# A change to a kernel

A Trainium2 kernel in raw Bass. Each change is traced through the code before it is run; then its result is given, and at the end why.

## The inputs

The reference program's inputs, by name, type and shape:

~~~text
x: float32 [16, 128, 256]
ctx_2048: float32 [16, 128, 256]
L0_attn_Wq: float32 [256, 256]
L0_attn_bq: float32 [256]
L0_attn_Wk: float32 [256, 256]
L0_attn_bk: float32 [256]
L0_attn_Wv: float32 [256, 256]
L0_attn_bv: float32 [256]
L0_attn_Wo: float32 [256, 256]
L0_attn_bo: float32 [256]
L0_attn_Wi: float32 [256, 1]
L0_attn_bi: float32 [1]
L0_xattn_ssm_kernel: float32 [16, 256]
L0_xattn_D: float32 [16]
L0_ffn_gate_w: float32 [16, 256]
L0_ffn_w1: bfloat16 [16, 176, 256]
L0_ffn_w2: bfloat16 [16, 256, 176]
L0_ffn_w3: bfloat16 [16, 176, 256]
L0_ffn_sw1: bfloat16 [352, 256]
L0_ffn_sw2: bfloat16 [256, 352]
L0_ffn_sw3: bfloat16 [352, 256]
~~~

## The kernel

This version passes the check below. Parts that the changes do not touch are left out, as marked.

~~~python
from contextlib import ExitStack
import concourse.bass as bass
# ... lines 3 to 8 stand in the diff
P = 128
B, S, D = 16, 128, 256
C = D // P
NH, HD = 16, 16
KEEP = 32
GROUPS = NH // 4
# ... lines 15 to 17 left out
HEADS, HEAD = 16, 8
DIAG = HEAD // 2 + 1
WRAP = HEAD + DIAG - 1
BH = B // 2
E, TOP, I = 16, 2, 176
KI = I // 2
SI = 2 * I
SP_ = [(0, P), (P, P), (2 * P, SI - 2 * P)]
NB = B * TOP
NT = NB + E - 1
ROWS = DIAG + 2 * 3
BY_PE = 5
C_ID, C_TRI, C_IOTA, C_HM, C_ONES, C_STRI = 0, 128, 256, 288, 296, 424
# ... lines 31 to 37 stand in the diff
            return ctx.enter_context(nc.sbuf_tensor(name, shape, dt))
        def ps(name, shape, dt=F32):
            return ctx.enter_context(nc.psum_tensor(name, shape, dt))
        def sem(name):
            return ctx.enter_context(nc.semaphore(name))
        cst = sb("cst", [P, C_W])
# ... lines 44 to 46 left out
        ident = cst[:, C_ID:C_ID + P]
        tri = cst[:, C_TRI:C_TRI + P]
        iota = cst[:, C_IOTA:C_IOTA + KEEP]
        headmask = cst[:, C_HM:C_HM + 8]
        roomy = sb("roomy", [P, E * 2 * D])
        wq, wk, wv, wo = (roomy[:, k * C * D:(k + 1) * C * D].rearrange("p (c n) -> p c n", c=C) for k in range(4))
# ... lines 53 to 59 stand in the diff
        chosenT = sb("chosenT", [B, P])
        chosen = sb("chosen", [P, B])
        place = sb("place", [P, B])
# ... lines 63 to 65 left out
        xbo = [sb(f"xbo{j}", [P, D]) for j in range(2)]
        qT = [sb(f"qT{j}", [P, C, S]) for j in range(2)]
# ... lines 68 to 73 left out
        probs = sb("probs", [P, GROUPS, S])
        den = sb("den", [P, NH])
        rec = sb("rec", [P, NH])
        attn = sb("attn", [P, D])
        attnT = sb("attnT", [P, C, S])
        res = [sb(f"res{j}", [P, D]) for j in range(2)]
# ... lines 80 to 83 left out
        x1r = [sb(f"x1r{j}", [P, D]) for j in range(2)]
        x1q = roomy[:, 4 * C * D:4 * C * D + HEADS * C * B * WRAP].rearrange(
            "p (h c b w) -> p h c b w", h=HEADS, c=C, b=B)
        kerp = sb("kerp", [HEADS, 2 * D])
        skipc = sb("skipc", [HEADS, 1])
        ctxr = [sb(f"ctxr{j}", [P, C, B, WRAP]) for j in range(2)]
        toe = [sb(f"toe{j}", [P, 2 * P]) for j in range(2)]
        NKV, NPR = BH * DIAG * HEAD, BH * ROWS * HEAD
        room = sb("room", [P, 2 * C * (NKV + NPR)])
        kv = [room[:, j * C * NKV:(j + 1) * C * NKV].rearrange("p (c b d i) -> p c b d i", c=C, b=BH, d=DIAG)
              for j in range(2)]
        prod = [room[:, 2 * C * NKV + j * C * NPR:2 * C * NKV + (j + 1) * C * NPR].rearrange(
# ... lines 96 to 101 left out
        conv = [shared_room[:, j * D:(j + 1) * D].rearrange("p (c f b i) -> p c f b i", c=C, f=2, b=BH) for j in range(2)]
        part = [sb(f"part{j}", [P, C, 2, BH, HEAD]) for j in range(2)]
        x1s = [sb(f"x1s{j}", [P, D]) for j in range(2)]
        res2 = [sb(f"res2{j}", [P, D]) for j in range(2)]
        x2r = [sb(f"x2r{j}", [P, D]) for j in range(2)]
        used = [0]
        def late(*shape):
            names = "abc"[:len(shape)]
            size = 1
            for d in shape:
                size *= d
            part = room[:, used[0]:used[0] + size]
            used[0] += size
            if len(shape) == 1:
                return part
            return part.rearrange(f"p ({' '.join(names)}) -> p {' '.join(names)}", **dict(zip(names[1:], shape[1:])))
        gw = sb("gw", [P, C, E])
        w13s = sb("w13s", [P, C, E, 2 * I])
# ... lines 120 to 133 stand in the diff
        slot = late(NB, E)
        over = late(E, 16)
        tiles = sb("tiles", [P, E])
# ... lines 137 to 168 stand in the diff
        p_qs = ps("p_qs", [P, 2, 512])
        p_q = p_qs[:, 0, :].rearrange("p (c s) -> p c s", c=C)
        p_s = p_qs[:, 1, :]
# ... lines 172 to 181 left out
        p_logit = p_o[:, 2 * P:2 * P + E]
# ... lines 183 to 185 left out
        p_a, p_b = p_kv[:, 0:SI], p_q[:, :, :].rearrange("p c s -> p (c s)")[:, 0:SI]
# ... lines 187 to 189 left out
        p_ab = [p_kv[:, 0:SI], p_q[:, :, :].rearrange("p c s -> p (c s)")[:, 0:SI]]
# ... lines 191 to 197 left out
        cst_in = sem("cst_in")
        w_in = sem("w_in")
        xall_in = sem("xall_in")
# ... lines 201 to 262 left out
        logit_done = sem("logit_done")
        logit_ready = sem("logit_ready")
        ffn_in = sem("ffn_in")
        zero_ready = sem("zero_ready")
        xsd_zeroed = sem("xsd_zeroed")
# ... lines 268 to 272 left out
        scattered = sem("scattered")
# ... lines 274 to 281 left out
        z0_ready = sem("z0_ready")
# ... lines 283 to 290 left out
        ys_ready = sem("ys_ready")
        fin = sem("fin")
        mv3_ready = sem("mv3_ready")
        ve3_ready = sem("ve3_ready")
        rs3_ready = sem("rs3_ready")
        out_ready = sem("out_ready")
# ... lines 297 to 317 stand in the diff
            names = "pqrs"[:len(ap.shape) - 1]
            part = ap[(bass.ds(b, 1),) + (slice(None),) * (len(ap.shape) - 1)]
            return part.rearrange(f"o {' '.join(names)} -> (o {names[0]}) {' '.join(names[1:])}")
        def one(b):
            return slice(b, b + 1) if known(b) else bass.ds(b, 1)
# ... lines 323 to 326 left out
        def known(b):
            return isinstance(b, int)
        block = ctx.enter_context(nc.Block())
# ... lines 330 to 336 stand in the diff
            sp.dma_start(colb[:, :], cols).then_inc(cst_in, 16)
            for w, a in ((wq, Wq), (wk, Wk), (wv, Wv), (wo, Wo)):
                sp.dma_start(w[:, :, :], a.rearrange("(c p) n -> p c n", p=P)).then_inc(w_in, 16)
            def load(b, j):
                if not (known(b) and b < 2):
                    sp.wait_ge(q_done, b - 1)
                sp.dma_start(xTr[j][:, :, :], at(xT, b)).then_inc(x_in[j], 16)
                if not (known(b) and b < 5):
                    store(b - 5, 1 - j)
            def store(b, j):
                sp.wait_ge(x1_ready, b + 1)
                sp.dma_start(at(x1d, b), x1r[j][:, :]).then_inc(x1_stored[j], 16)
            steps(sp, load, first=5, last=1)
            for b in range(B - 5, B):
                store(b, b % 2)
            def load_head(h, j):
                if known(h) and h < 2:
                    if h == 0:
                        sp.wait_ge(ker_out, 16)
                else:
                    sp.wait_ge(kv_made, h * 2 - 2)
                    sp.wait_ge(conv_done, h * 2 - 2)
                sp.dma_start(ctxr[j][:, :, :, :], at(ctxd, h)).then_inc(head_in[j], 16)
                row = kerd[one(h), D - P + 1:D - P + 2]
                sp.dma_start(toe[j][:, :], bass.AP(row.tensor, row.offset, [[1, P], [1, 2 * P]])).then_inc(head_in[j], 16)
            def load_x1(h, j):
                if known(h) and h < 2:
                    if h == 0:
                        for k in range(2):
                            sp.wait_ge(x1_stored[k], 8 * B)
                else:
                    sp.wait_ge(res2_ready, h - 1)
                sp.dma_start(x1s[j][:, :], x1d[:, h * HEAD:(h + 1) * HEAD, :] if known(h) else
# ... lines 370 to 416 stand in the diff
            pe.wait_ge(cst_in, 64)
            pe.wait_ge(imp_done, 1)
            pe.transpose(p_y[0:B, 0:P], imp[:, :], ident).then_inc(impT_done, 1)
            pe.wait_ge(mask_done, 1)
            pe.transpose(p_s[:, 0:B], chosenT[:, :], cst[0:B, C_ID:C_ID + B]).then_inc(maskT_done, 1)
# ... lines 422 to 435 left out
            for c in range(C):
                for b in range(B):
                    last = pe.matmul(p_sel[c][:, b * KEEP:(b + 1) * KEEP], xall[:, b, c * P:(c + 1) * P],
# ... lines 439 to 447 left out
            for n in range(B // 4):
# ... lines 449 to 451 left out
                last = pe.matmul(o, cst[0:1, C_ONES:C_ONES + P], rowb[0:1, 2, :], start=False, stop=True)
# ... lines 453 to 456 left out
            def scores(b, j):
# ... lines 458 to 461 left out
                for c in range(C):
                    last = pe.matmul(p_s[:, c * 256:(c + 1) * 256], qT[j][:, c, :], kbd[j][:, c, :, :],
# ... lines 464 to 468 left out
            def scores_T(b, j):
# ... lines 470 to 472 left out
                for g in range(GROUPS):
                    pe.matmul(p_t[:, g, :], kbd[j][:, g // 2, (g % 2) * 4:(g % 2) * 4 + 4, :], qT[j][:, g // 2, :],
# ... lines 475 to 478 left out
            def weigh(b, j):
                pe.wait_ge(p_ready, b + 1)
                for g in range(GROUPS):
                    last = pe.matmul(o_v[:, g, :, :], probs[:, g, :],
                                     vbd[:, one(b), g, :, :].rearrange("p o r d -> p (o r) d"), start=True, stop=True)
# ... lines 484 to 508 left out
            def step(b, j):
                def has(d):
                    return not known(b) or b + d < B
                if has(1):
                    turn_max(b + 1, 1 - j)
                weigh(b, j)
                if has(1):
                    scores_T(b + 1, 1 - j)
                turn_attn(b, j)
                if has(2):
                    scores(b + 2, j)
                project(b, j)
                if has(3):
                    queries(b + 3, 1 - j)
                if not (known(b) and b < 2):
                    turn_x1(b - 2, j)
            steps(pe, step, first=3, last=3)
# ... lines 526 to 537 left out
            def add(h, f, j):
# ... lines 539 to 558 left out
            def turn_x2(h, j):
# ... lines 560 to 562 left out
                for c in range(C):
                    last = pe.transpose(p_x[:, c, :], x2r[j][:, c * P:(c + 1) * P], ident)
                last.then_inc(x2T_done, 1)
            def score(h, j, turned):
# ... lines 567 to 570 left out
                for c in range(C):
                    last = pe.matmul(p_logit, x2T[j][:, c, :], gw[:, c, :], start=(c == 0), stop=(c == C - 1))
                last.then_inc(logit_done, 1)
# ... lines 574 to 579 left out
            def second(h, j):
                more = not (known(h) and h == HEADS - 1)
                late = not (known(h) and h < 3)
                if more:
                    convolve(h + 1, 0, 1 - j)
                if late:
                    turn_x2(h - 3, 1 - j)
                add(h, 0, j)
                if late:
# ... lines 589 to 591 left out
                if more:
                    convolve(h + 1, 1, 1 - j)
                add(h, 1, j)
            steps(pe, second, n=HEADS, first=4, last=2)
            turn_x2(HEADS - 3, 1)
            score(HEADS - 3, 1, HEADS - 1)
            turn_back(HEADS - 1, 1)
            for h in (HEADS - 2, HEADS - 1):
                turn_x2(h, h % 2)
                score(h, h % 2, HEADS)
            pe.wait_ge(hot_ready, 1)
            pe.matmul(p_rank, cst[:, C_STRI:C_STRI + P], hot[:, :, :], start=True, stop=True)
            pe.matmul(p_sum, cst[:, C_ONES:C_ONES + P], hot[:, :, :].rearrange("p n e -> p e n"), start=True, stop=True).then_inc(rank_done, 1)
            def shared_up(b, j):
# ... lines 606 to 612 stand in the diff
                pe.wait_ge(sh_ready, b + 1)
                if not (known(b) and b < 1):
                    pe.wait_ge(shT_ready, b)
# ... lines 616 to 618 left out
            def shared_down(b, j):
                pe.wait_ge(shT_ready, b + 1)
                if not (known(b) and b < 1):
                    pe.wait_ge(z0_ready, b)
# ... lines 623 to 631 left out
            steps(pe, shared)
            pe.wait_ge(owner_ready, 1)
            pe.wait_ge(w2_in, 16)
            pe.wait_ge(z0_ready, B)
            def expert(t):
                return pe.value_load(owner[0:1, one(t)], min_val=0, max_val=E - 1)
            def turn_in(t, j):
                pe.wait_ge(xs_in[j], 16 + 16 * (t // 2) if known(t) else (t - j) * 8 + 16)
                if not (known(t) and t < 1):
                    pe.wait_ge(xsT_ready, t)
                for c in range(C):
                    last = pe.transpose(p_xs[:, c, :], xs[j][:, c * P:(c + 1) * P], ident)
                last.then_inc(xsT_done, 1)
            def up(t, j):
                e = expert(t)
                pe.wait_ge(xsT_ready, t + 1)
                for c in range(C):
                    last = pe.matmul(p_ab[j], xsT[j][:, c, :],
                                     w13s[:, c, bass.ds(e, 1), :].rearrange("p o n -> p (o n)"),
                                     start=(c == 0), stop=(c == C - 1))
                last.then_inc(ab_done, 1)
# ... lines 653 to 659 left out
            def down(t, j):
                e = expert(t)
                pe.wait_ge(hidT_ready, t + 1)
                if not (known(t) and t < 1):
                    pe.wait_ge(ys_ready, t)
                for k in range(2):
                    last = pe.matmul(p_ye, hidT[j][:, k, :],
                                     w2s[:, bass.ds(e, 1), k, :].rearrange("p o n -> p (o n)"),
# ... lines 668 to 683 stand in the diff
            def chain(ins):
                ins.then_inc(dve, 1)
                done[0] += 1
# ... lines 687 to 691 left out
            v.memset(half[:, 0:1], EPS)
            v.memset(half[:, 1:2], -0.5).then_inc(setup, 1)
            v.wait_ge(cst_in, 64)
# ... lines 695 to 701 stand in the diff
            v.wait_ge(impT_done, 1)
            chain(v.tensor_copy(impT[:, 0, :], p_y[0:B, 0:P]))
            for n in range(4):
# ... lines 705 to 711 left out
            chain(v.tensor_tensor(place[:, :], chosen[:, :], p_o[:, 0:B], ALU.mult))
            v.tensor_tensor(pick[:, :, :], iota.rearrange("p (o k) -> p o k", o=1).to_broadcast([P, B, KEEP]),
                            place[:, :].rearrange("p (b o) -> p b o", o=1).to_broadcast([P, B, KEEP]),
# ... lines 715 to 727 left out
            def chase(b, j, n):
# ... lines 729 to 736 left out
                v.scalar_tensor_tensor(out=neg2[j][:, 1, :], in0=mx[:, :], scalar=0.0, in1=neg2[j][:, 0, :],
                                       op0=ALU.min, op1=ALU.subtract).then_inc(dve, 1)
                v.wait_ge(dve, n(3))
                v.tensor_tensor(negm[j][:, :], neg2[j][:, 0, :], neg2[j][:, 1, :], ALU.add).then_inc(neg2_ready, 1)
            def normalise(b, j):
# ... lines 742 to 744 left out
                v.scalar_tensor_tensor(out=den[:, :], in0=zero_e[j][:, :], scalar=float(S - KEEP),
                                       in1=ov[:, :, HD], op0=ALU.mult, op1=ALU.add).then_inc(dve, 1)
# ... lines 747 to 749 left out
                v.tensor_tensor(attn[:, :].rearrange("p (h d) -> p h d", d=HD), ov[:, :, 0:HD],
                                rec[:, :].rearrange("p (h o) -> p h o", o=1).to_broadcast([P, NH, HD]),
                                ALU.mult).then_inc(attn_ready, 1)
            def layer1(b, j):
# ... lines 754 to 758 left out
                v.tensor_tensor(res[j][:, :], p_y[:, 256:512], xbo[j][:, :], ALU.add).then_inc(res_ready, 1)
# ... lines 760 to 765 left out
            def x1_out(b, j):
# ... lines 767 to 770 left out
                v.tensor_scalar(x1r[j][:, :], res[j][:, :], mv[j][:, 0:1], rstd[j][:, 0:1], ALU.subtract,
                                ALU.mult).then_inc(x1_ready, 1)
            for b in range(2):
                chase(b, b, lambda n: links + 3 * b + n)
            def step(b, j):
                normalise(b, j)
                if not known(b) or b + 2 < B:
                    chase(b + 2, j, lambda n: chain_at(b, 2 + n))
                layer1(b, j)
            steps(v, step, first=3, last=3)
            x1_out(B - 1, 1)
            def window(ap, n):
                return bass.AP(ap.tensor, ap.offset, [list(ap.ap[0]), [WRAP, BH], [1, n], [1, HEAD]])
# ... lines 784 to 814 left out
            def second(b, j):
# ... lines 816 to 819 left out
                v.tensor_tensor(res2[j][:, :], p_back, x1s[j][:, :], ALU.add).then_inc(res2_ready, 1)
# ... lines 821 to 828 left out
            def x2(b, j):
                v.wait_ge(rstd2_ready, b + 1)
                if not (known(b) and b < 2):
                    v.wait_ge(x2_stored[j], (b - j) * 8)
                v.tensor_scalar(x2r[j][:, :], res2[j][:, :], mv[j][:, 0:1], rstd[j][:, 0:1], ALU.subtract,
                                ALU.mult).then_inc(x2_ready, 1)
            def scores_out(b, j):
                v.wait_ge(logit_done, b + 1)
                if known(b):
                    v.tensor_copy(logit[:, b, :], p_logit).then_inc(logit_ready, 1)
                else:
                    v.tensor_scalar(logit[:, one(b), :].rearrange("p o e -> p (o e)"), p_logit, 1.0, None,
                                    ALU.mult).then_inc(logit_ready, 1)
# ... lines 842 to 851 left out
            steps(v, second_step, n=HEADS, first=4, last=0)
            v.wait_ge(prod_done, 2 * HEADS)
            sums(HEADS - 1, 1, 1)
            scores_out(HEADS - 4, 0)
            second(HEADS - 1, 1)
            x2(HEADS - 1, 1)
            for h in range(HEADS - 3, HEADS):
# ... lines 859 to 868 left out
            for b in range(B):
                last = v.max_index(bestix[:, b, :], best[:, b, :], logit[:, b, :])
            then(last)
            then(v.tensor_copy(ixf[:, :].rearrange("p (b k) -> p b k", k=TOP), bestix[:, :, 0:TOP]))
            v.tensor_tensor(hot[:, :, :],
                            cst[:, C_N:C_N + E].rearrange("p (o e) -> p o e", o=1).to_broadcast([P, NB, E]),
                            ixf[:, :].rearrange("p (n o) -> p n o", o=1).to_broadcast([P, NB, E]),
# ... lines 876 to 878 left out
            then(v.tensor_tensor_scan(upto[:, :, :].rearrange("p e n -> p (e n)"),
                                      cst[:, C_NEW:C_NEW + E * NB], p_sum, 0.0, ALU.mult, ALU.add))
            then(v.tensor_tensor(over[:, :, :],
                                 upto[:, :, NB - 1:NB].to_broadcast([P, E, 16]),
                                 cst[:, C_M:C_M + 16].rearrange("p (o m) -> p o m", o=1).to_broadcast([P, E, 16]),
                                 ALU.is_gt))
            then(v.tensor_reduce(tiles[:, :], over[:, :, :], AX.X, ALU.add))
            then(v.tensor_tensor_scan(endt[:, :], cst[:, C_ONES:C_ONES + E], tiles[:, :], 0.0, ALU.mult, ALU.add))
            then(v.tensor_tensor(base[:, :], endt[:, :], tiles[:, :], ALU.subtract))
            then(v.tensor_tensor(slot[:, :, :], upto[:, :, :].rearrange("p e n -> p n e"),
                                 p_sum.rearrange("p (e n) -> p n e", e=E), ALU.subtract))
            then(v.tensor_tensor(slot[:, :, :], slot[:, :, :], p_rank.rearrange("p (n e) -> p n e", e=E), ALU.add))
            then(v.tensor_scalar(base[:, :], base[:, :], float(P), None, ALU.mult))
            then(v.tensor_tensor(slot[:, :, :], slot[:, :, :],
                                 base[:, :].rearrange("p (o e) -> p o e", o=1).to_broadcast([P, NB, E]), ALU.add))
            then(v.tensor_tensor(slot[:, :, :], slot[:, :, :], hot[:, :, :], ALU.mult))
            then(v.tensor_reduce(posf[:, :], slot[:, :, :], AX.X, ALU.add))
            v.tensor_copy(pos[:, :], posf[:, :]).then_inc(pos_ready, 1)
            then(v.tensor_tensor(ended[:, :, :],
                                 endt[0:1, :].rearrange("p (o e) -> p o e", o=1).to_broadcast([1, NT, E]),
                                 cst[0:1, C_N:C_N + NT].rearrange("p (t o) -> p t o", o=1).to_broadcast([1, NT, E]),
                                 ALU.is_le))
            then(v.tensor_reduce(ownf[:, :], ended[:, :, :], AX.X, ALU.add))
            v.tensor_scalar(owner[:, :], ownf[:, :], float(E - 1), None, ALU.min).then_inc(owner_ready, 1)
            v.wait_ge(sg_ready, 1)
            then(v.tensor_tensor(sgsum[:, :], sg[:, :, 0], sg[:, :, 1], ALU.add))
            then(v.reciprocal(sgsum[:, :], sgsum[:, :]))
            v.tensor_tensor(wts[:, :, :], sg[:, :, :],
                            sgsum[:, :].rearrange("p (b o) -> p b o", o=1).to_broadcast([P, B, TOP]),
                            ALU.mult).then_inc(wts_ready, 1)
            for j in range(2):
                v.wait_ge(x2_stored[j], 8 * B)
            def shared_h(b, j):
                v.wait_ge(ssil_ready, b + 1)
                v.tensor_tensor(sh[:, :], ssil[:, :], p_b, ALU.mult).then_inc(sh_ready, 1)
# ... lines 914 to 920 stand in the diff
                    shared_h(b + 1, 1 - j)
                shared_z(b, j)
            steps(v, shared)
            def hidden(t, j):
                v.wait_ge(sil_ready, t + 1)
                v.tensor_tensor(hid[j][:, :], sil[j][:, :], p_ab[j][:, I:2 * I], ALU.mult).then_inc(hid_ready, 1)
            def y_out(t, j):
                v.wait_ge(ye_done, t + 1)
                if not (known(t) and t < 2):
                    v.wait_ge(ys_stored[j], (t - j) * 8)
                v.tensor_copy(ys[j][:, :], p_ye).then_inc(ys_ready, 1)
            hidden(0, 0)
            def tile(t, j):
                if not (known(t) and t == NT - 1):
                    hidden(t + 1, 1 - j)
                y_out(t, j)
            steps(v, tile, n=NT, last=1)
            v.wait_ge(wts_ready, 1)
            m = [0]
            def four(k, f):
                for b in range(k, k + SLOTS):
                    f(b).then_inc(fin, 1)
# ... lines 943 to 951 stand in the diff
                for b in range(k, k + SLOTS):
                    last = v.bn_aggr(mv3[:, b, :], st3[:, b, :])
# ... lines 954 to 960 stand in the diff
            a.wait_ge(setup, 3)
            a.wait_ge(gathered, C)
# ... lines 963 to 972 left out
            def queries_out(b, j):
# ... lines 974 to 976 left out
                for c in range(C):
                    last = a.activation(qT[j][:, c, :], p_q[:, c, 0:S], ACT.Identity, bias=bqs[:, c:c + 1], scale=SCALE)
# ... lines 979 to 987 left out
            def exps(b, j):
# ... lines 989 to 991 left out
                a.activation(probs[:, :, :], p_t[:, :, :], ACT.Exp).then_inc(p_ready, 1)
# ... lines 993 to 995 left out
            def x1q_copy(b):
                for lo, n in ((0, HEAD), (HEAD, WRAP - HEAD)):
                    last = a.copy(x1q[:, :, :, one(b), lo:lo + n].rearrange("p h c o i -> p c h (o i)"),
                                  p_x[:, :, :].rearrange("p c (h i) -> p c h i", i=HEAD)[:, :, :, 0:n])
# ... lines 1000 to 1005 left out
            def step(b, j):
                def has(d):
                    return not known(b) or b + d < B
                if not (known(b) and b < 3):
                    a.wait_ge(x1T_done, b - 2)
                if has(1):
                    max_out(b + 1, 1 - j)
                elif not (known(b) and b < 3):
                    x1q_copy(b - 3)
                if has(1):
                    exps(b + 1, 1 - j)
                attn_out(b, j)
                if has(3):
                    queries_out(b + 3, 1 - j)
            steps(a, step, first=3, last=3)
# ... lines 1021 to 1030 left out
            def x2T_copy(h, j):
# ... lines 1032 to 1034 left out
                a.copy(x2T[j][:, :, :], p_x[:, :, :]).then_inc(x2T_ready, 1)
# ... lines 1036 to 1040 left out
            steps(a, second, n=HEADS, first=4, last=0)
            for h in range(HEADS - 3, HEADS):
                x2T_copy(h, h % 2)
            a.wait_ge(route, 1)
            a.activation(sg[:, :, :], best[:, :, 0:TOP], ACT.Sigmoid).then_inc(sg_ready, 1)
            def shared_silu(b, j):
                a.wait_ge(sa_done, b + 1)
                a.activation(ssil[:, :], p_a, ACT.Silu).then_inc(ssil_ready, 1)
# ... lines 1049 to 1057 left out
            steps(a, shared)
            def xsT_copy(t, j):
                a.wait_ge(xsT_done, t + 1)
                a.copy(xsT[j][:, :, :], p_xs[:, :, :]).then_inc(xsT_ready, 1)
            def silu(t, j):
                a.wait_ge(ab_done, t + 1)
                a.activation(sil[j][:, :], p_ab[j][:, 0:I], ACT.Silu).then_inc(sil_ready, 1)
            def hidT_copy(t, j):
# ... lines 1066 to 1080 stand in the diff
            g.wait_ge(ker_zero, 1)
            g.dma_start(kerp[:, D:2 * D], ker).then_inc(ker_in, 16)
            g.dma_start(skipc[:, :], skip).then_inc(ker_in, 16)
            g.wait_ge(ker_in, 32)
# ... lines 1085 to 1094 stand in the diff
            g.dma_start(sw13s[:, :, :], sw13).then_inc(ffn_in, 16)
            g.dma_start(sw2s[:, :, :], sw2).then_inc(ffn_in, 16)
            g.wait_ge(setup, 3)
            def blocks(b, j):
                g.tensor_tensor(kbd[j][:, :, :, :],
                                keyT[:, :, b * KEEP:(b + 1) * KEEP].rearrange("p c (o k) -> p c o k", o=1)
                                .to_broadcast([P, C, 8, KEEP]) if known(b) else
                                keyT[:, :, bass.ds(b * KEEP, KEEP)].rearrange("p c (o k) -> p c o k", o=1)
                                .to_broadcast([P, C, 8, KEEP]),
# ... lines 1104 to 1110 stand in the diff
                g.tensor_tensor(vare[:, :], mv[j][:, 1:2], half[:, 0:1], ALU.add).then_inc(pool, 1)
                g.wait_ge(pool, b + 1)
                g.tensor_tensor(rstd[j][:, :], vare[:, :], half[:, 1:2], ALU.pow).then_inc(rstd_ready, 1)
            g.wait_ge(xall_in, 64)
            g.wait_ge(cst_in, 64)
# ... lines 1116 to 1122 left out
            def step(b, j):
                if not (known(b) and b < 1):
                    if not known(b) or b + 3 < B:
                        g.wait_ge(t_done, b + 2)
                    g.wait_ge(res_ready, b)
                    norm(b - 1, 1 - j)
                else:
                    g.wait_ge(t_done, 2)
                if not known(b) or b + 3 < B:
                    blocks(b + 3, 1 - j)
                if not (known(b) and (b < 1 or b + 1 >= B)):
# ... lines 1134 to 1139 stand in the diff
                if not (known(h) and h < 1):
                    g.wait_ge(conv_done, u - 1)
                for c in range(C):
                    k = ctxr[j][:, c, f * BH:(f + 1) * BH, 0:HEAD]
                    a0 = bass.AP(k.tensor, k.offset, [list(k.ap[0]), [WRAP, BH], [0, DIAG], [1, HEAD]])
                    a1 = bass.AP(k.tensor, k.offset, [list(k.ap[0]), [WRAP, BH], [1, DIAG], [1, HEAD]])
                    last = g.tensor_tensor(kv[f][:, c, :, :, :], a0, a1, ALU.mult)
                last.then_inc(kv_made, 1)
            def norm2(b, j):
                g.wait_ge(mv2_ready, b + 1)
                g.tensor_tensor(vare[:, :], mv[j][:, 1:2], half[:, 0:1], ALU.add).then_inc(pool, 1)
# ... lines 1151 to 1157 left out
            steps(g, second, n=HEADS, first=4, last=0)
            g.wait_ge(prod_done, 2 * HEADS)
            g.dma_start(w2s, w2).then_inc(w2_in, 16)
            for h in range(HEADS - 3, HEADS):
                norm2(h, h % 2)
            def norm3(k):
                r = slice(k * SLOTS, (k + 1) * SLOTS)
                g.wait_ge(mv3_ready, k + 1)
                g.tensor_tensor(ve3[:, r], mv3[:, r, 1], half[:, 0:1].to_broadcast([P, SLOTS]), ALU.add
                                ).then_inc(ve3_ready, 1)
# ... lines 1168 to 1187 stand in the diff
    import numpy as np
    t = np.zeros((P, C_W), np.float32)
    i = np.arange(P)
    t[:, C_ID:C_ID + P] = np.eye(P)
    t[:, C_TRI:C_TRI + P] = i[:, None] <= i[None, :]
    t[:, C_IOTA:C_IOTA + KEEP] = np.arange(1, KEEP + 1)
    t[:, C_HM:C_HM + 8] = i[:, None] // HD == np.arange(8)[None, :]
    t[:, C_ONES:C_ONES + P] = 1.0
    t[:, C_STRI:C_STRI + P] = i[:, None] < i[None, :]
# ... lines 1197 to 1202 stand in the diff
    t = np.zeros((P, P + GROUPS * P), np.float32)
    t[:, 0:P] = np.eye(P)
    n = np.arange(GROUPS * P)
    t[0:2 * NH, P:] = np.arange(2 * NH)[:, None] % NH == (n // P * 4 + n % P // KEEP)[None, :]
    return t.astype(bf16)
def kernel(**inputs):
    import numpy as np
# ... lines 1210 to 1212 left out
    a = {k: np.asarray(v) for k, v in inputs.items()}
    x = a["x"]
    bq, bk, bi = a["L0_attn_bq"], a["L0_attn_bk"], a["L0_attn_bi"]
    arrays = {
        "x": x,
        "constb": tables_bf16(a["L0_ffn_w1"].dtype),
        "xT": np.ascontiguousarray(x.reshape(B, S, C, P).transpose(0, 3, 2, 1)),
        "ctx": np.ascontiguousarray(np.take(
            a["ctx_2048"].reshape(B, HEADS, HEAD, C, P)[:, :, :, :, ::-1], np.arange(WRAP) % HEAD, axis=2
        ).transpose(1, 4, 3, 0, 2)),
        "ker": a["L0_xattn_ssm_kernel"],
        "skip": a["L0_xattn_D"].reshape(HEADS, 1),
        "Wq": a["L0_attn_Wq"], "Wk": a["L0_attn_Wk"], "Wv": a["L0_attn_Wv"], "Wo": a["L0_attn_Wo"],
        "cols": np.ascontiguousarray(np.concatenate([bq.reshape(C, P).T, bk.reshape(C, P).T,
                                                     np.broadcast_to(bi, (P, 1))], axis=1)),
        "rows": np.stack([a["L0_attn_Wi"].reshape(-1), a["L0_attn_bo"], a["L0_attn_bv"]]),
        "consts": tables(),
        "gate": np.ascontiguousarray(a["L0_ffn_gate_w"].T.reshape(C, P, E).transpose(1, 0, 2)),
        "w13": np.ascontiguousarray(np.concatenate([a["L0_ffn_w1"], a["L0_ffn_w3"]], axis=1)
                                    .reshape(E, 2 * I, C, P).transpose(3, 2, 0, 1)),
        "w2": np.ascontiguousarray(a["L0_ffn_w2"].reshape(E, D, 2, KI).transpose(3, 0, 2, 1)),
        "sw13": np.ascontiguousarray(np.concatenate([a["L0_ffn_sw1"], a["L0_ffn_sw3"]], axis=0)
                                     .reshape(2 * SI, C, P).transpose(2, 1, 0)),
        "sw2": np.ascontiguousarray(np.pad(a["L0_ffn_sw2"], ((0, 0), (0, 3 * P - SI))).reshape(D, 3, P)
                                    .transpose(2, 1, 0)),
    }
    args = [nc.dram_tensor(f"in_{n}_dram", v.shape, mybir.dt.from_np(v.dtype), kind="ExternalInput").ap()
            for n, v in arrays.items()]
    out = nc.dram_tensor("out_0_dram", (B, S, D), F32, kind="ExternalOutput").ap()
# ... lines 1242 to 1244 left out
~~~

## The check

Each version is built for the chip and then run in the instruction-level simulator with its race detector on. The run must end, and the outputs must be finite and agree with the reference within bounds. A version can fail by a data race, a semaphore race, a deadlock, NaN or inf, wrong values, a read of memory that it has not written, or a refusal by the build. The simulator fills memory that was never written with NaN and refuses most reads of bytes that still belong to an earlier tile.

## Change 1, to the kernel above

~~~diff
--- before.py
+++ after.py
@@ -3,6 +3,7 @@
 from concourse import mybir
 F32 = mybir.dt.float32
 BF16 = mybir.dt.bfloat16
+U32 = mybir.dt.uint32
 ALU = mybir.AluOpType
 ACT = mybir.ActivationFunctionType
 AX = mybir.AxisListType
@@ -31,7 +32,8 @@
 C_N = C_STRI + P
 C_M = C_N + 64
 C_NEW = C_M + 16
-C_W = C_NEW + E * NB
+C_PAIR = C_NEW + E * NB
+C_W = C_PAIR + NB + 2
 def decoder_layer(nc, x, constb, xT, ctxd, ker, skip, Wq, Wk, Wv, Wo, cols, rows, consts, gate, w13, w2, sw13, sw2, out):
     with ExitStack() as ctx:
         def sb(name, shape, dt=F32):
@@ -53,7 +55,7 @@
         colb = sb("colb", [P, 5])
         bqs = sb("bqs", [P, C])
         rowb = sb("rowb", [P, 3, D])
-        xall = sb("xall", [P, B, D])
+        xall = sb("xall", [P, B, D + 1])
         imp = sb("imp", [P, B])
         impT = sb("impT", [B, 5, P])
         top8 = sb("top8", [B, 4, 8])
@@ -120,14 +122,14 @@
         w2s = roomy[0:KI, :].rearrange("p (e k n) -> p e k n", e=E, k=2)
         sw13s = sb("sw13s", [P, C, 2 * SI])
         sw2s = sb("sw2s", [P, 3, D])
-        zeros = sb("zeros", [P, D])
+        zeros = room[:, 0:2 * (D + 1)].rearrange("p (o d) -> p o d", o=2)
         x2T = [sb(f"x2T{j}", [P, C, S]) for j in range(2)]
         x2all = xall
         junk = w13s[:, :, :, :].rearrange("p c e n -> p (c e n)")[:, 0:B * D].rearrange("p (b d) -> p b d", b=B)
         z0 = shared_room[:, 0:B * D].rearrange("p (b d) -> p b d", b=B)
         logit = sb("logit", [P, B, E])
         best = sb("best", [P, B, 8])
-        bestix = sb("bestix", [P, B, 8], mybir.dt.uint32)
+        bestix = sb("bestix", [P, B, 8], U32)
         ixf = sb("ixf", [P, NB])
         hot = late(NB, E)
         upto = late(E, NB)
@@ -137,32 +139,34 @@
         endt = sb("endt", [P, E])
         base = sb("base", [P, E])
         posf = sb("posf", [P, NB])
-        pos = sb("pos", [P, NB], mybir.dt.uint32)
+        pos = sb("pos", [P, NB], U32)
         ended = sb("ended", [1, NT, E])
         ownf = sb("ownf", [1, NT])
         owner = sb("owner", [1, NT], mybir.dt.int32)
         sg = sb("sg", [P, B, TOP])
         sgsum = sb("sgsum", [P, B])
         wts = sb("wts", [P, B, TOP])
-        ssil = sb("ssil", [P, SI])
+        ssil = probs[:, :, :].rearrange("p g s -> p (g s)")[:, 0:SI]
         sh = sb("sh", [P, SI])
         shT = sb("shT", [P, 3, S])
-        xs = [late(D) for j in range(2)]
+        xs = [late(D + 1) for j in range(2)]
+        idr = [sb(f"idr{k}", [P, 1], U32) for k in range(4)]
         xsT = x2T
+        x2S = qT
         sil = [late(I) for j in range(2)]
         hid = [late(I) for j in range(2)]
         hidT = [late(2, P)[0:KI] for j in range(2)]
         ys = [late(D) for j in range(2)]
         SLOTS = 4
         yg = w13s[:, :, :, :].rearrange("p c e n -> p (c e n)")[:, 0:B * TOP * D].rearrange(
-            "p (b t d) -> p b t d", b=B, t=TOP)
+            "p (t b d) -> p t b d", b=B, t=TOP)
         st3 = sb("st3", [P, B, 6])
         mv3 = sb("mv3", [P, B, 2])
         ve3 = sb("ve3", [P, B])
         rs3 = sb("rs3", [P, B])
         x2Td = nc.dram_tensor("x2Td", (B, P, C, S), F32).ap()
-        xsd = nc.dram_tensor("xsd", (NT * P, D), F32).ap()
-        ysd = nc.dram_tensor("ysd", (NT * P, D), F32).ap()
+        xsd = nc.dram_tensor("xsd", (NT * P, D + 1), F32).ap()
+        ypd = nc.dram_tensor("ypd", ((NB + 2) * P, D), F32).ap()
         kerd = nc.dram_tensor("kerd", (HEADS, 2 * D), F32).ap()
         x1d = nc.dram_tensor("x1d", (B, S, D), F32).ap()
         p_kv = ps("p_kv", [P, 512])
@@ -297,21 +301,23 @@
         out_stored = sem("out_stored")
         w2_in = sem("w2_in")
         x2T_stored = [sem(f"x2T_stored{j}") for j in range(2)]
+        id_ready = sem("id_ready")
+        pairs_next = sem("pairs_next")
         x2T_in = [sem(f"x2T_in{j}") for j in range(2)]
         xs_in = [sem(f"xs_in{j}") for j in range(2)]
         ys_stored = [sem(f"ys_stored{j}") for j in range(2)]
         y_in = [sem(f"y_in{k}") for k in range(SLOTS)]
         x2_stored = [sem(f"x2_stored{j}") for j in range(2)]
         x_v = x.rearrange("b s d -> s b d")
-        def steps(eng, step, n=B, first=2, last=2):
+        def steps(eng, step, n=B, first=2, last=2, ways=2):
             for b in range(first):
-                step(b, b % 2)
-            assert (n - first - last) % 2 == 0
-            with eng.Fori(0, (n - first - last) // 2) as i:
-                for k in range(2):
-                    step(i * 2 + (first + k), (first + k) % 2)
+                step(b, b % ways)
+            assert (n - first - last) % ways == 0
+            with eng.Fori(0, (n - first - last) // ways) as i:
+                for k in range(ways):
+                    step(i * ways + (first + k), (first + k) % ways)
             for b in range(n - last, n):
-                step(b, b % 2)
+                step(b, b % ways)
         def at(ap, b):
             if known(b):
                 return ap[b]
@@ -330,7 +336,7 @@
         @block.sync
         def _(sp):
             for q in range(4):
-                sp.dma_start(xall[:, q * 4:q * 4 + 4, :], x_v[:, q * 4:q * 4 + 4, :]).then_inc(xall_in, 16)
+                sp.dma_start(xall[:, q * 4:q * 4 + 4, 0:D], x_v[:, q * 4:q * 4 + 4, :]).then_inc(xall_in, 16)
             sp.dma_start(cst[:, :], consts).then_inc(cst_in, 16)
             sp.dma_start(cstb[:, :], constb).then_inc(cst_in, 16)
             sp.dma_start(rowb[:, :, :], rows.rearrange("(o a) d -> o a d", o=1).to_broadcast([P, 3, D])).then_inc(cst_in, 16)
@@ -370,47 +376,51 @@
                              x1d[:, bass.ds(h * HEAD, HEAD), :]).then_inc(x1_back[j], 16)
             def store_x2(h, j):
                 sp.wait_ge(x2_ready, h + 1)
-                sp.dma_start(x2all[:, one(h), :].rearrange("p o d -> p (o d)"), x2r[j][:, :]).then_inc(x2_stored[j], 16)
+                sp.dma_start(x2all[:, one(h), 0:D].rearrange("p o d -> p (o d)"), x2r[j][:, :]).then_inc(x2_stored[j], 16)
+            def store_x2T(h, j):
                 sp.wait_ge(x2T_ready, h + 1)
                 sp.dma_start(at(x2Td, h), x2T[j][:, :, :]).then_inc(x2T_stored[j], 16)
             def second(h, j):
                 load_head(h, j)
                 if not (known(h) and h < 1):
                     load_x1(h - 1, 1 - j)
+                if not (known(h) and h < 3):
+                    store_x2(h - 3, 1 - j)
                 if not (known(h) and h < 4):
-                    store_x2(h - 4, j)
+                    store_x2T(h - 4, j)
             steps(sp, second, n=HEADS, first=4, last=0)
             load_x1(HEADS - 1, 1)
             for h in range(HEADS - 4, HEADS):
-                store_x2(h, h % 2)
+                if h + 1 < HEADS:
+                    store_x2(h + 1, 1 - h % 2)
+                store_x2T(h, h % 2)
             for j in range(2):
                 sp.wait_ge(x2T_stored[j], 8 * HEADS)
             def load_x2T(b, j):
-                if known(b) and b < 2:
-                    sp.wait_ge(logit_done, B)
-                else:
+                if not (known(b) and b < 2):
                     sp.wait_ge(sa_done, b - 1)
-                sp.dma_start(x2T[j][:, :, :], at(x2Td, b)).then_inc(x2T_in[j], 16)
+                sp.dma_start(x2S[j][:, :, :], at(x2Td, b)).then_inc(x2T_in[j], 16)
             steps(sp, load_x2T)
             xs_v = xsd.rearrange("(t p) d -> t p d", p=P)
-            ys_v = ysd.rearrange("(t p) d -> t p d", p=P)
             def load_tile(t, j):
                 if known(t) and t < 2:
-                    sp.wait_ge(scattered, 16 * NB)
+                    if t == 0:
+                        sp.wait_ge(scattered, 16 * NB)
                 else:
                     sp.wait_ge(xsT_done, t - 1)
+                    sp.wait_ge(id_ready, t - 1)
                 sp.dma_start(xs[j][:, :], at(xs_v, t)).then_inc(xs_in[j], 16)
-                if not (known(t) and t < 3):
-                    store_tile(t - 3, 1 - j)
-            def store_tile(t, j):
-                sp.wait_ge(ys_ready, t + 1)
-                sp.dma_start(at(ys_v, t), ys[j][:, :]).then_inc(ys_stored[j], 16)
-            steps(sp, load_tile, n=NT, first=4, last=1)
-            for t in range(NT - 3, NT):
-                store_tile(t, t % 2)
+            steps(sp, load_tile, n=NT, last=1)
+            for j in range(2):
+                sp.wait_ge(ys_stored[j], 16 * ((NT + 1 - j) // 2))
+            yp_v = ypd[0:NB * P, :].rearrange("(i b p) d -> i p b d", i=TOP, p=P)
+            for k in range(B // SLOTS):
+                for i in range(TOP):
+                    sp.dma_start(yg[:, i, k * SLOTS:(k + 1) * SLOTS, :],
+                                 at(yp_v, i)[:, k * SLOTS:(k + 1) * SLOTS, :]).then_inc(y_in[k], 16)
             for h in range(HEADS):
                 sp.wait_ge(out_ready, h + 1)
-                sp.dma_start(out[:, h * HEAD:(h + 1) * HEAD, :], x2all[:, h, :]).then_inc(out_stored, 16)
+                sp.dma_start(out[:, h * HEAD:(h + 1) * HEAD, :], x2all[:, h, 0:D]).then_inc(out_stored, 16)
             sp.wait_ge(out_stored, 16 * HEADS)
         @block.tensor
         def _(pe):
@@ -606,7 +616,7 @@
                 pe.wait_ge(x2T_in[j], 16 + 16 * (b // 2) if known(b) else (b - j) * 8 + 16)
                 for k, p in enumerate((p_a, p_b)):
                     for c in range(C):
-                        last = pe.matmul(p, x2T[j][:, c, :], sw13s[:, c, k * SI:(k + 1) * SI],
+                        last = pe.matmul(p, x2S[j][:, c, :], sw13s[:, c, k * SI:(k + 1) * SI],
                                          start=(c == 0), stop=(c == C - 1))
                 last.then_inc(sa_done, 1)
             def shared_turn(b, j):
@@ -668,16 +678,18 @@
                                      start=(k == 0), stop=(k == 1))
                 last.then_inc(ye_done, 1)
             turn_in(0, 0)
+            turn_in(1, 1)
             up(0, 0)
             def tile(t, j):
-                more = not (known(t) and t == NT - 1)
-                if more:
-                    turn_in(t + 1, 1 - j)
+                def has(d):
+                    return not known(t) or t + d < NT
+                if has(1):
+                    up(t + 1, 1 - j)
                 turn_mid(t, j)
-                if more:
-                    up(t + 1, 1 - j)
+                if has(2):
+                    turn_in(t + 2, j)
                 down(t, j)
-            steps(pe, tile, n=NT, last=1)
+            steps(pe, tile, n=NT, first=3, last=2)
         @block.vector
         def _(v):
             done = [0]
@@ -695,7 +707,7 @@
             v.wait_ge(xall_in, 64)
             v.tensor_scalar(bqs[:, :], colb[:, 0:C], SCALE, None, ALU.mult).then_inc(setup, 1)
             for b in range(B):
-                last = v.tensor_tensor_reduce(junk[:, b, :], xall[:, b, :], rowb[:, 0, :], 1.0, 0.0, ALU.mult, ALU.add,
+                last = v.tensor_tensor_reduce(junk[:, b, :], xall[:, b, 0:D], rowb[:, 0, :], 1.0, 0.0, ALU.mult, ALU.add,
                                               imp[:, b:b + 1])
             chain(last)
             v.tensor_scalar(imp[:, :], imp[:, :], colb[:, 4:5], None, ALU.add).then_inc(imp_done, 1)
@@ -914,7 +926,7 @@
             def shared_z(b, j):
                 v.wait_ge(z_done, b + 1)
                 v.tensor_tensor(z0[:, one(b), :].rearrange("p o d -> p (o d)"), p_z,
-                                x2all[:, one(b), :].rearrange("p o d -> p (o d)"), ALU.add).then_inc(z0_ready, 1)
+                                x2all[:, one(b), 0:D].rearrange("p o d -> p (o d)"), ALU.add).then_inc(z0_ready, 1)
             shared_h(0, 0)
             def shared(b, j):
                 if not (known(b) and b == B - 1):
@@ -943,9 +955,9 @@
                     m[0] += 1
                 v.wait_ge(fin, m[0])
             for k in range(0, B, SLOTS):
-                v.wait_ge(y_in[k // SLOTS], 16 * SLOTS * TOP)
+                v.wait_ge(y_in[k // SLOTS], 16 * TOP)
                 for i in range(TOP):
-                    four(k, lambda b: v.scalar_tensor_tensor(out=z0[:, b, :], in0=yg[:, b, i, :],
+                    four(k, lambda b: v.scalar_tensor_tensor(out=z0[:, b, :], in0=yg[:, i, b, :],
                                                              scalar=wts[:, b, i:i + 1], in1=z0[:, b, :],
                                                              op0=ALU.mult, op1=ALU.add))
                 four(k, lambda b: v.bn_stats(st3[:, b, :], z0[:, b, :]))
@@ -954,7 +966,7 @@
                 last.then_inc(mv3_ready, 1)
                 v.wait_ge(rs3_ready, k // SLOTS + 1)
                 for b in range(k, k + SLOTS):
-                    v.tensor_scalar(x2all[:, b, :], z0[:, b, :], mv3[:, b, 0:1], rs3[:, b:b + 1], ALU.subtract,
+                    v.tensor_scalar(x2all[:, b, 0:D], z0[:, b, :], mv3[:, b, 0:1], rs3[:, b:b + 1], ALU.subtract,
                                     ALU.mult).then_inc(out_ready, 1)
         @block.scalar
         def _(a):
@@ -1066,15 +1078,17 @@
                 a.wait_ge(hidT_done, t + 1)
                 a.copy(hidT[j][:, :, :], p_hid).then_inc(hidT_ready, 1)
             xsT_copy(0, 0)
+            xsT_copy(1, 1)
             silu(0, 0)
             def tile(t, j):
-                more = not (known(t) and t == NT - 1)
-                if more:
-                    xsT_copy(t + 1, 1 - j)
+                def has(d):
+                    return not known(t) or t + d < NT
+                if has(1):
+                    silu(t + 1, 1 - j)
                 hidT_copy(t, j)
-                if more:
-                    silu(t + 1, 1 - j)
-            steps(a, tile, n=NT, last=1)
+                if has(2):
+                    xsT_copy(t + 2, j)
+            steps(a, tile, n=NT, first=3, last=2)
         @block.gpsimd
         def _(g):
             g.memset(kerp[:, :], 0.0).then_inc(ker_zero, 1)
@@ -1085,10 +1099,15 @@
             g.tensor_tensor(kerp[:, D:D + 1], kerp[:, D:D + 1], skipc[:, :], ALU.add).then_inc(ker_sum, 1)
             g.wait_ge(ker_sum, 1)
             g.dma_start(kerd, kerp[:, :]).then_inc(ker_out, 16)
-            g.memset(zeros[:, :], 0.0).then_inc(zero_ready, 1)
+            g.memset(zeros[:, :, :], 0.0).then_inc(zero_ready, 1)
             g.wait_ge(zero_ready, 1)
-            g.dma_start(xsd.rearrange("(p t) d -> p t d", p=P),
-                        zeros[:, :].rearrange("p (o d) -> p o d", o=1).to_broadcast([P, NT, D])).then_inc(xsd_zeroed, 16)
+            g.wait_ge(cst_in, 64)
+            g.tensor_copy(zeros[:, :, D].bitcast(U32), cst[:, C_PAIR + NB:C_PAIR + NB + 2]).then_inc(zero_ready, 1)
+            g.wait_ge(zero_ready, 2)
+            xs_z = xsd.rearrange("(t p) d -> p t d", p=P)
+            for j in range(2):
+                g.dma_start(xs_z[:, j:NT:2, :], zeros[:, j:j + 1, :].to_broadcast([P, (NT + 1 - j) // 2, D + 1])
+                            ).then_inc(xsd_zeroed, 16)
             g.dma_start(gw[:, :, :], gate).then_inc(ffn_in, 16)
             g.wait_ge(imp_done, 1)
             g.dma_start(w13s[:, :, :, :], w13).then_inc(ffn_in, 16)
@@ -1104,7 +1123,7 @@
                                 headmask.rearrange("p (c h k) -> p c h k", c=1, k=1).to_broadcast([P, C, 8, KEEP]),
                                 ALU.mult).then_inc(kbd_ready, 1)
             def residual(b, j):
-                g.tensor_tensor(xbo[j][:, :], xall[:, one(b), :].rearrange("p o d -> p (o d)"), rowb[:, 1, :],
+                g.tensor_tensor(xbo[j][:, :], xall[:, one(b), 0:D].rearrange("p o d -> p (o d)"), rowb[:, 1, :],
                                 ALU.add).then_inc(xbo_ready, 1)
             def norm(b, j):
                 g.wait_ge(mv_ready, b + 1)
@@ -1134,6 +1153,7 @@
                     residual(b + 1, 1 - j)
             steps(g, step, first=3, last=3)
             norm(B - 1, 1)
+            g.wait_ge(xsd_zeroed, 32)
             def multiply(h, f, j):
                 u = h * 2 + f
                 g.wait_ge(head_in[j], 32 + 32 * (h // 2) if known(h) else (h - j) * 16 + 32)
@@ -1168,20 +1188,36 @@
                 g.wait_ge(ve3_ready, k + 1)
                 g.tensor_tensor(rs3[:, r], ve3[:, r], half[:, 1:2].to_broadcast([P, SLOTS]), ALU.pow
                                 ).then_inc(rs3_ready, 1)
-            g.wait_ge(xsd_zeroed, 16)
+            g.wait_ge(xsd_zeroed, 32)
             for j in range(2):
                 g.wait_ge(x2_stored[j], 8 * B)
             g.wait_ge(pos_ready, 1)
-            for n in range(NB):
-                g.indirect_dma_start(xsd, bass.IndirectOffsetOnAxis(pos[:, n:n + 1], 0), x2all[:, n // TOP, :], None
-                                     ).then_inc(scattered, 16)
-            for j in range(2):
-                g.wait_ge(ys_stored[j], 16 * ((NT + 1 - j) // 2))
-            for b in range(B):
-                for i in range(TOP):
-                    g.indirect_dma_start(yg[:, b, i, :], None, ysd,
-                                         bass.IndirectOffsetOnAxis(pos[:, b * TOP + i:b * TOP + i + 1], 0)
-                                         ).then_inc(y_in[b // SLOTS], 16)
+            for i in range(TOP):
+                if i > 0:
+                    g.wait_ge(scattered, 16 * B * i)
+                g.tensor_copy(x2all[:, :, D].bitcast(U32), cst[:, C_PAIR + i * B:C_PAIR + (i + 1) * B]
+                              ).then_inc(pairs_next, 1)
+                g.wait_ge(pairs_next, i + 1)
+                for b in range(B):
+                    n = b * TOP + i
+                    g.indirect_dma_start(xsd, bass.IndirectOffsetOnAxis(pos[:, n:n + 1], 0), x2all[:, b, :], None
+                                         ).then_inc(scattered, 16)
+            def places(t, k):
+                g.wait_ge(xs_in[k % 2], 16 + 16 * (t // 2) if known(t) else (t - k % 2) * 8 + 16)
+                if not (known(t) and t < 4):
+                    g.wait_ge(ys_stored[k % 2], (t - 2 - k % 2) * 8)
+                g.tensor_tensor(idr[k][:, :], xs[k % 2][:, D:D + 1].bitcast(U32), cst[:, C_M:C_M + 1].bitcast(U32),
+                                ALU.add).then_inc(id_ready, 1)
+            def store_tile(t, k):
+                g.wait_ge(ys_ready, t + 1)
+                g.wait_ge(id_ready, min(t + 2, NT) if known(t) else t + 2)
+                if not (known(t) and t + 2 >= NT):
+                    places(t + 2, (k + 2) % 4)
+                g.indirect_dma_start(ypd, bass.IndirectOffsetOnAxis(idr[k][:, 0:1], 0), ys[k % 2][:, :], None
+                                     ).then_inc(ys_stored[k % 2], 16)
+            places(0, 0)
+            places(1, 1)
+            steps(g, store_tile, n=NT, first=4, last=3, ways=4)
             for k in range(B // SLOTS):
                 norm3(k)
 def tables():
@@ -1197,6 +1233,7 @@
     t[:, C_N:C_N + 64] = np.arange(64)
     t[:, C_M:C_M + 16] = np.arange(16) * P
     t[:, C_NEW:C_NEW + E * NB] = np.arange(E * NB) % NB != 0
+    t[:, C_PAIR:C_PAIR + NB + 2] = i[:, None] + np.arange(NB + 2) * P
     return t
 def tables_bf16(bf16):
     import numpy as np
~~~

### Trace

1. Diff in order.
- Constants: `U32`; `C_PAIR` widens `cst` by 34 columns holding p + 128n.
- `xall`/`x2all`: rows become 257 wide.
- `zeros` moves to `room[:, 0:514]`; `ssil` onto `probs`; `xs` becomes 257 wide; `idr[4]` is new; `x2S = qT`; `yg` becomes (t b d); `xsd` is 257 wide; `ysd` becomes `ypd` with 34*128 rows.
- New semaphores `id_ready` and `pairs_next`; `steps` gains `ways`.
- SP: `store_x2` one head earlier, the `logit_done` wait removed, tile stores moved off SP, plain `yg` loads added.
- PE and ACT: expert loop reordered. V: 0:D slices, `y_in` target 32.
- GpSimd: padding ids, two zeroing DMAs, pair column, `places` and the indirect `store_tile`.

2. Space. `late` takes hot 512, upto 512, slot 512, over 256, xs 514, sil 352, hid 352, hidT 512, ys 512: 4034 elements. `room` holds 2*2*(320+704) = 4096. It fits. The separate `zeros` and `ssil` go, so SBUF use outside `room` shrinks.

3. `zeros` occupies the first 514 elements of `kv[0]` (640 long). Can a head product overwrite it while the zeroing DMAs read? `kv` is written by GpSimd in `multiply`, and `g.wait_ge(xsd_zeroed, 32)` stands after `norm(B - 1, 1)` and before it. Two DMAs of 16 give 32. `prod` starts at 1280, clear of it. The id copy follows `zero_ready` 1 and `cst_in` 64 (four DMAs), and the DMAs follow `zero_ready` 2. NT = 47: the even slice has 24 tiles, the odd 23, matching `(NT + 1 - j) // 2`.

4. Pad ids are 4096+p for even tiles and 4224+p for odd ones; `ypd` has 4352 rows. The copy converts float to uint32, exact this far below 2^24.

5. Pair column. Trip i=0 writes b*128+p at column D after `x2_stored` reached 128 on both. Sixteen scatters go out; trip i=1 waits `scattered` 256, the full count, before rewriting the column. `n = b * TOP + i` selects the matching position. V's concurrent `shared_z` reads only 0:D, so the bytes are disjoint. Every scattered column has a writer before it is read.

6. `places` adds `xs[...,D]` to `C_M` column 0, which is `0 * P`, zero bits. The Trainium skill says a GpSimd add with both inputs and output one 32-bit integer dtype is exact; all three are U32, so the ids survive. Scatter indices within one tile are unique: real pairs differ, and pads differ by p.

7. Could two tiles write the same pad rows unordered? Tiles 0 and 2 both may write 4096+p. `places(2)` has no `ys_stored` wait. However `store_tile(2)` waits `ys_ready` 3, and V's `y_out(2)` first waits `ys_stored[0]` at (2-0)*8 = 16, tile 0 landed. In general t follows t-2; even and odd tiles use different rows. Ordered through V, which also keeps only one store in flight per semaphore.

8. `idr` and `xs`. `places(4, 0)` waits `ys_stored[0]` 16, so `idr[0]` is free. A middle trip t=20 runs `places(22, 2)`: it waits xs_in[0] at 22*8+16 = 192, twelve loads, and ys_stored[0] at 160, tiles 0 to 18. Last: t=44 runs `places(46, 2)`; t=45 and 46 wait `id_ready` 47. `steps` with first 4, last 3 leaves 40 = 10*4. SP reloads `xs` after `xsT_done` t-1 and `id_ready` t-1, so both readers of tile t-2 have finished; no two loads share one `xs_in` count.

9. Deadlock in the expert loop? PE issues turn_in 0, turn_in 1, up 0; ACT copies 0 and 1, then silu 0. Tile 0: PE up(1) needs `xsT_ready` 2, given. ACT silu(1) needs `ab_done` 2, given by up(1) ahead of turn_mid(0). Then hidT_copy(0), and turn_in(2) needs load 2, which needs `xsT_done` 1 and `id_ready` 1, both early. GpSimd at store(0) waits `ys_ready` 1, then load 2, neither depending on its later work. For a middle t, load t needs places(t-2), issued in store(t-4), which needs y_out(t-4); PE at tile t-2 has already issued down(t-3). At the end `has` stops turn_in at 46 and up at 46. No cycle.

10. PSUM in the reordered loop. up(t+1) now precedes turn_mid(t). Its target `p_ab[1-j]` was last read for tile t-1 by `hidden(t-1)`, itself after silu. The lines of `turn_mid` are left out; it consumes `hid` and needs its ready count, so turn_mid(t-1), earlier on PE, covers those reads if that wait is unchanged. up(t+1) can overlap reads of `p_ab[j]`; `p_kv` and `p_q` are different banks.

11. Other bank overlaps: the placements of `p_hid`, `p_xs` and `p_ye` are left out. Earlier, hidT_copy(t) could overlap up(t+1), y_out(t-1) could overlap up(t+1), and xsT_copy(t+1) could overlap turn_mid(t). The passing version therefore already exercised `p_hid` against `p_ab`, `p_ye` against `p_ab`, and `p_xs` against `p_hid`; in the new order, the overlaps silu(t+1) beside y_out(t-1) and turn_in(t+2) beside hidT_copy(t) are among these pairs. `xsT[j]` is rewritten for t+2 only after turn_in(t+2), behind up(t) on PE, whose matmuls complete in order.

12. Removed `logit_done` wait. The load now targets `qT`, last read by PE in layer 1. SP has waited `x2T_stored` 128 on both, which follows ACT copies and PE transposes issued after that layer. `x2T` becomes `xsT` only after scattering and scoring. `ssil` on `probs`: silu waits `sa_done`, from PE behind the last `weigh`.

13. SP head loop. At h it waits x2(h-3), then x2T(h-4). Could x2(h-3) need load h+1? V's tail places x2(15) directly after second(15), and GpSimd's tail starts norm2 at 13, so norm2(h-3) falls by step h, needing at most head h. The step bodies are left out, but nothing printed ties x2(h-3) to head h+1. Tail: x2 stores 13, 14, 15 and x2T 12 to 15, so sixteen each.

14. Final loads. SP waits 384 and 368 on `ys_stored` (24 and 23 stores). `yp_v` is (i b p), matching id (i*16+b)*128+p, and `yg[:, i, b, :]` is read after `y_in` 32, two DMAs. `yg` covers `w13s`, whose last `up` precedes those stores. Only the 4096 real rows are read, and all are written.

15. Weighing: no fault follows from the printed lines. The riskiest new access is the repeated pad rows of `ypd`, closed by V's `v.wait_ge(ys_stored[j], (t - j) * 8)`. Remaining doubt lies in builder acceptance of the strided bitcast copies and in the omitted step bodies. The forecast is a pass.

Verdict before the run: it passes the check (chance of passing: 82 in 100).

### Result

The version passed the check.

## Why change 1 passed

A near version failed with a data race:

~~~text
RaceCondition: Single-core race (core 0)
READ(idr1) without proper synchronization with prior op WRITE(idr1) which is Pool instruction #302, but this READ is only synchronized with Pool instructions through #300.
Prior Instruction I-3508 :  PL TensorTensor wait:S[ys_stored1]>=R[Pool_tmp_3469] out=[dt.uint32@idr1_set:[[1, 128], [1, 1]]] in=[dt.uint32@room_set+2305:[[4096, 128], [1, 1]], dt.uint32@cst_set+616:[[1178, 128], [1, 1]]] op=AluOpType.add  update:S[id_ready]++1
[cut]
~~~

From that version to this one:

~~~diff
--- before.py
+++ after.py
@@ -1211,4 +1211,5 @@
             def store_tile(t, k):
                 g.wait_ge(ys_ready, t + 1)
+                g.wait_ge(id_ready, min(t + 2, NT) if known(t) else t + 2)
                 if not (known(t) and t + 2 >= NT):
                     places(t + 2, (k + 2) % 4)
@@ -1217,5 +1218,4 @@
             places(0, 0)
             places(1, 1)
-            g.wait_ge(id_ready, 2)
             steps(g, store_tile, n=NT, first=4, last=3, ways=4)
             for k in range(B // SLOTS):
~~~

The easiest break was the small index tile: `places` writes `idr[k]` with a Pool add, and an indirect DMA issued from Pool reads it two calls later. The message implies the rule, since that DMA is the only reader of `idr` in the printed code: Pool issue order does not synchronize that read with the write. The Trainium skill's GPSIMD page agrees that consecutive Pool instructions are no barrier between the cores.

`g.wait_ge(id_ready, min(t + 2, NT) if known(t) else t + 2)` closes it. When `store_tile(t)` begins, `places` 0 to t+1 have been issued, so the wait covers every add so far.

The near version had only `g.wait_ge(id_ready, 2)` before the loop. For most t, ordering still arrived indirectly: `down(t)` follows `turn_in(t + 2, j)`, whose load waited `id_ready` t+1, covering `places(t)`. At t = 45 there is no `turn_in(47)`. The newest load behind `ys_ready` 46 is tile 46, which waited `id_ready` 45, so only `places` 0 to 44 are covered.

`places(45, 1)` is issued by `store_tile(43, 3)`, the loop's last call. That fits the register-valued wait on `ys_stored1`, the target `idr1`, and write #302 against #300 (likely `places(44)`). The reader is cut from the message; `store_tile(45, 1)` is likely. The passing version waits for 47 there.

On a chip. No chip run of this version is shown, and a pass in the simulator leaves that open.

The trace in hindsight. Step 8 touched the main risk: it recorded that "t=45 and 46 wait `id_ready` 47", which is right, since min(47, 47) and min(48, 47) are both 47. It checked reuse of `idr` and the reloads of `xs`, but did not say that the DMA's read of `idr` needs this wait against Pool's own earlier add. Step 15 named the pad rows of `ypd` as riskiest; step 7's ordering there holds. Steps 10, 11 and 13 rested on left-out lines. The pass settles, for the build and simulator, the doubt about the strided bitcast copies and shows no failure from the omitted bodies.

To carry over. When a Pool compute instruction writes the index tile of an indirect DMA issued from Pool, look for a completion wait between them; where ordering comes only through a prefetch chain on other engines, check the last trips, where that prefetch stops.
